# A change to a kernel

A Trainium2 kernel in raw Bass. Each change is traced through the code before it is run; then its result is given, and at the end why.

## The inputs

The reference program's inputs, by name, type and shape:

~~~text
x: float32 [4, 256, 48, 48]
L0_conv_w1: float32 [128, 256, 7, 7]
L0_conv_b1: float32 [128]
L0_conv_w2: float32 [49, 128, 1, 1]
L0_conv_b2: float32 [49]
L0_conv_bn_gamma: float32 [49]
L0_conv_bn_beta: float32 [49]
L0_conv_bn_mean: float32 [49]
L0_conv_bn_var: float32 [49]
L0_ffn_Wr: float32 [256, 8]
L0_ffn_br: float32 [8]
L0_ffn_W1: float32 [8, 256, 512]
L0_ffn_b1: float32 [8, 512]
L0_ffn_W2: float32 [8, 512, 256]
L0_ffn_b2: float32 [8, 256]
L0_ffn_gamma: float32 [256]
L0_ffn_beta: float32 [256]
~~~

## The kernel

This version passes the check below. Parts that the changes do not touch are left out, as marked.

~~~python
from contextlib import ExitStack
import concourse.bass as bass
from concourse import mybir
from concourse.bass import ds
ALU = mybir.AluOpType
ACT = mybir.ActivationFunctionType
F32 = mybir.dt.float32
F32R = mybir.dt.float32r
F16 = mybir.dt.float16
U32 = mybir.dt.uint32
AX = mybir.AxisListType
P = 128
B, C, HH, WW = 4, 256, 48, 48
KS = 7
ROWS = [3, 0, 1, 2, 4, 5, 6]
TAPS = KS * KS
SIDE = HH // 2
IMGS = B * 4
PIX = SIDE * SIDE
N = IMGS * PIX
SB = N // B
CC = C // P
CMID = 128
TR = 4
TT = TR * SIDE
NT = SIDE // TR
BI = IMGS // B
MO = 6
TILES = SIDE // MO
POINTS = [p for a in (1.0, 0.625, 1.5, 0.375, 3.0) for p in (a, -a)] + [0.0]
NP = len(POINTS) + 1
PAIRS = (NP - 2) // 2
ROWT = SIDE * TILES
BW = BI * ROWT
VCOLS = NP * TR * TILES
V_TURNS = CC * NT // 2
OG = 16
W_IN_V = 5
DATA_BITS, TAP_BITS = 11, 14
ATT_SCALE = 1024.0
EPAD = 66
LN_STEPS = 2 * NT + 2
# ... lines 43 to 50 stand in the diff
    def __init__(self, eng, sem, run, per, first=0):
        self.eng, self.sem, self.base, self.n = eng, sem, run * per, first
    def did(self, ins):
        self.n += 1
        ins.then_inc(self.sem, 1)
    def settle(self):
        after(self.eng, self.sem, self.base + self.n)
    def at(self, n):
        assert self.n == n, (self.n, n)
def after(eng, sem, value):
    if isinstance(value, int) and value <= 0:
        return
    eng.wait_ge(sem, value)
# ... lines 64 to 74 left out
def toom_tables():
    import numpy as np
    data, taps, back = np.zeros((NP, NP)), np.zeros((NP, KS)), np.zeros(NP)
# ... lines 78 to 91 left out
        back[k] = 1.0 / (norm * by_data * by_taps)
# ... lines 93 to 111 left out
BROWS = 5
TB = BROWS * SIDE
NB = -(-SIDE // BROWS)
TL = PIX - (NB - 1) * TB
# ... lines 116 to 119 left out
XB = 4
SBANKS, OBANKS = 3, 3
EARLY = IMGS - BI
GROUPS = ((0, EARLY, 8), (EARLY, BI, SIDE))
EARLY_SLOTS = {(7, 0): 4, (7, 1): 4, (8, 0): 4, (8, 1): 4, (9, 0): 3, (9, 1): 3, (10, 0): 3, (10, 1): 3, (11, 0): 3, (11, 1): 2}
LATE_SLOTS = {8: 2, 9: 3, 10: 3, 11: 3}
TURN_AT = {2: 0, 4: 1, 5: 2, 6: 3}
# ... lines 127 to 133 stand in the diff
GW = G0 + max(window(d, h, 0) for d, h in HHS) + P
LO = 64
MAP = NB * TB
FILED = IMGS - 2 * BI
def spread_table():
    import numpy as np
    g = np.zeros((LO + TAPS, len(EDGE) + 1, GW), np.float16)
    for v, w in enumerate([SIDE // 2] + EDGE):
        for ki in range(KS):
            for kj in range(KS):
# ... lines 144 to 150 stand in the diff
    PAIRS_OG = OGS // 2
    U_TURNS = PAIRS_OG * PIECES // 2
# ... lines 153 to 159 stand in the diff
    with ExitStack() as ctx:
        def sb(name, shape, dt):
            return ctx.enter_context(nc.sbuf_tensor(name, shape, dt))
        def ps(name, shape):
            return ctx.enter_context(nc.psum_tensor(name, shape, F32))
        def sem(name):
            return ctx.enter_context(nc.semaphore(name))
        U = sb("U", [P, NP, 2, PIECES, CMID], F16)
        V = sb("V", [P, 2, 2, NP, CC, BI, ROWT], F16)
        xall = sb("xa", [P, XBUFS, NT, C], F32)
# ... lines 170 to 183 stand in the diff
        mx = sb("mx", [TT, BI, NT], F32)
        sm = sb("sm", [TT, BI, NT], F32)
        w2s = E[0:TAPS, 0, 0:CMID]
        w2T = sb("w2T", [CMID, TAPS], F32)
        bnp = sb("bnp", [TAPS, 8], F32)
        brow = sb("brow", [1, NT, TAPS], F32)
        ones = sb("ones", [P, P], F32)
# ... lines 191 to 194 left out
        back_w = sb("back_w", [CMID, 1], F32)
        ydata = work[:, 0:6 * BW]
# ... lines 197 to 202 stand in the diff
        UP = 2 * PIECES * CMID
        def spread_part(flat, at, d, imgs):
            nb, cols = (NB, TB) if d == 0 else (NB - 1, R * SIDE if d < 0 else TB)
            end = at + imgs * nb * cols
            return flat[0:TB, at:end].rearrange("p (n t o) -> p n t o", n=imgs, t=nb), end
        G_COLS = (GW * (len(EDGE) + 1) + 7) // 8 * 8
        G = Uf[0:LO + TAPS, 0:GW * (len(EDGE) + 1)].rearrange("p (v x) -> p v x", x=GW)
        A, ends = [{}, {}], {2: G_COLS}
        for g, (_, imgs, _) in enumerate(GROUPS):
            homes = ((Vf[0], (0, 0)), (Vf[0], (0, 1)), (Vf[0], (-1, 0)), (Uf, (1, 0)), (Uf, (-1, 1)), (Uf, (1, 1)))
# ... lines 213 to 229 stand in the diff
        at = 2 * NB * IMGS
        st2 = small[0][0:TB, at:at + 6 * NB].rearrange("p (t x) -> p t x", t=NB)
        mv2 = small[0][0:TB, at + 6 * NB:at + 8 * NB].rearrange("p (t x) -> p t x", t=NB)
        ve2, nmean2, mhalf2 = (small[0][0:TB, at + k * NB:at + (k + 1) * NB] for k in (8, 9, 10))
        shifts = small[0][:, at + 11 * NB:at + 11 * NB + B]
        sT = small[1][0:NB * 2 * BI, 0:2 * TB].rearrange("p (s x) -> p s x", s=2)
        pM = ps("pM", [P, 3, 512])
        pV = ps("pV", [P, 2, 512])
        pL = ps("pL", [P, 512])
        pA = ps("pA", [P, 2, 512])
        pC = pA[:, 1, :]
# ... lines 241 to 263 left out
        rstd_step = sem("rstd_step1")
# ... lines 265 to 267 left out
        vlo_ready = sem("vlo_ready")
        m_ready = sem("m_ready")
# ... lines 270 to 273 left out
        sm_step = sem("sm_step")
        exp_ready = sem("exp_ready")
        aT_ready = sem("aT_ready")
        ahi_ready = sem("ahi_ready")
        alo_ready = sem("alo_ready")
        at_stored = [sem(f"at_stored{i}") for i in range(2)]
        g_loaded = sem("g_loaded")
        c_loaded = sem("c_loaded")
# ... lines 282 to 288 stand in the diff
        pads_set = sem("pads_set")
# ... lines 290 to 292 left out
        o_ready = sem("o_ready")
        t_step = sem("t_step")
        rstd_step2 = sem("rstd_step2")
        tokens_summed = sem("tokens_summed")
        shifts_summed = sem("shifts_summed")
        mean_step = sem("mean_step")
# ... lines 299 to 305 stand in the diff
            if d:
# ... lines 307 to 326 left out
        def rows_of(t):
            return TB if t < NB - 1 else TL
        def halves(dram, n, tile):
            at = n * PIX
            whole = dram[at:at + (NB - 1) * TB, :].rearrange("(t p) c -> p t c", p=TB)
            return (whole, tile[:, 0:NB - 1, :]), (dram[at + (NB - 1) * TB:at + PIX, :], tile[0:TL, NB - 1, :])
# ... lines 333 to 355 left out
        def normed(b, i):
            return b * SM_STEPS + (NORMED[i] if b < B - 2 else SM_EACH * (i + 1))
# ... lines 358 to 380 left out
        def _(sp):
            def load_x(n):
                s = n % XBUFS
                if n >= XBUFS:
                    sp.wait_ge(v_turned, V_TURNS * (n - XBUFS + 1))
                    sp.wait_ge(xlo_split, n - XBUFS + 1)
                src = xt[n * PIX:(n + 1) * PIX, :].rearrange("(t p) c -> p t c", p=TT)
                sp.dma_start(xa[:, s], src).then_inc(x_loaded[s], 16)
# ... lines 389 to 396 left out
            sp.dma_start(Td[:, :], data_d).then_inc(tab_loaded, 16)
            load_x(1)
            sp.dma_start(Gt[:, :], tap_d).then_inc(tap_loaded, 16)
            sp.dma_start(ident[:, :], ident_d).then_inc(id_loaded, 16)
# ... lines 401 to 405 left out
            sp.dma_start(w2s, w2).then_inc(par_loaded, 16)
            for k, v in enumerate((b2, bn_gamma, bn_beta, bn_mean, bn_var)):
                sp.dma_start(bnp[:, k:k + 1], v).then_inc(par_loaded, 16)
            sp.dma_start(b1s[:, :], b1).then_inc(par_loaded, 16)
# ... lines 410 to 412 left out
            for b in range(B):
                n, last = BI * (b + 1), BI * (b - 1)
# ... lines 415 to 421 left out
            def load_back(n):
                if n >= XB:
                    sp.wait_ge(o_ready, T_SUMS * (n - XB + 1))
                else:
                    sp.wait_ge(m_ready, NP * (B - 1) + X_FREE[n])
                at = n * PIX
                whole = xs_d[at:at + (NB - 1) * TB].rearrange("(t p) a c -> p t (a c)", p=TB)
# ... lines 429 to 467 stand in the diff
            nc.gpsimd.memset(ones[:, :], 1.0).then_inc(set_up, 1)
            nc.gpsimd.memset(E[:, :, NT * TAPS:], 0.0).then_inc(set_up, 1)
            pool.wait_ge(set_up, POOL_SET)
# ... lines 471 to 490 stand in the diff
                pool.wait_ge(t_step, (n + 1) * T_STEPS)
                nc.gpsimd.tensor_tensor(rstd, ve2, mhalf2, ALU.pow).then_inc(rstd_step2, 1)
                pool.wait_ge(rstd_step2, 2 * n + 1)
# ... lines 494 to 499 stand in the diff
            pool.wait_ge(maps_cleared, 1)
            pool.wait_ge(m_ready, NP * (B - 1) + A_FREE)
# ... lines 502 to 506 left out
            pool.wait_ge(m_ready, NP * (B - 1) + NP - 2)
            nc.gpsimd.memset(mhalf2, -0.5).then_inc(set_up2, 1)
            pool.wait_ge(m_ready, NP * B)
# ... lines 510 to 515 left out
        def _(act):
            def normalise_x(n):
                act.wait_ge(rstd_step, 2 * (n + 1))
                for t in range(NT):
                    last = nc.scalar.activation(xa[:, n % XBUFS, t, :], xa[:, n % XBUFS, t, :], ACT.Identity,
                                                bias=shift[:, n % 2, t:t + 1], scale=rstd[:, n % 2, t:t + 1])
                last.then_inc(xn_ready, 1)
# ... lines 523 to 528 left out
            def v_high(m):
                b = m // (BI * V_TURNS)
                act.wait_ge(v_turned, m + 1)
                if b >= 2:
                    act.wait_ge(m_ready, NP * (b - 1))
# ... lines 534 to 537 left out
            def copy_m(b, p):
                act.wait_ge(m_ready, NP * b + 2 * p + 1)
# ... lines 540 to 543 left out
                nc.scalar.activation(msb[:, p % 2, :], pM[:, (NP * b + 2 * p) % 3, 0:BW], ACT.Copy,
                                     scale=BACK[2 * p]).then_inc(m_copied, 1)
            def relu(b, i):
                act.wait_ge(y_step, (b + 1) * Y_STEPS)
                k = ydata[:, i * PIX:(i + 1) * PIX]
                nc.scalar.activation(k, k, ACT.Relu, bias=b1s[:, 0:1], scale=back_w[:, 0:1]).then_inc(k1_ready, 1)
            def exp(b, i):
                act.wait_ge(sm_step, shifted(b, i))
                nc.scalar.activation(E[:, i, 0:NT * TAPS], E[:, i, 0:NT * TAPS], ACT.Exp).then_inc(exp_ready, 1)
            def a_high(b, i):
# ... lines 554 to 556 left out
                if n < FILED and n >= 2:
                    act.wait_ge(at_stored[n % 2], 16 * (n // 2))
# ... lines 559 to 563 left out
            def x_high(n):
                act.wait_ge(xn_ready, n + 1)
# ... lines 566 to 575 stand in the diff
                act.dma_start(rows[:, 0:(NB - 1) * TB].rearrange("q (t p) -> t q p", p=TB),
                              sT[0:(NB - 1) * 2 * BI, b % 2, :]).then_inc(stats_stored[b % 2], 16)
                act.dma_start(rows[:, (NB - 1) * TB:], sT[(NB - 1) * 2 * BI:, b % 2, 0:TL]).then_inc(stats_stored[b % 2], 16)
            def spread_high(items):
                for u in items:
                    act.wait_ge(spread, u + 1)
                    if u == 0:
                        act.wait_ge(m_ready, NP * (B - 1))
                        act.wait_ge(a_zeroed, 2)
                    if u == NE:
                        act.wait_ge(m_ready, NP * B)
# ... lines 587 to 594 left out
            for pair in range(PAIRS_OG):
# ... lines 596 to 605 left out
                if pair == 1:
                    act.wait_ge(w2_turned, 2)
                    nc.scalar.copy(w2T[:, :], pL[:, 0:TAPS]).then_inc(w2_ready, 1)
# ... lines 609 to 636 left out
            spread_high(early_items(NP - 1, 1))
# ... lines 638 to 643 stand in the diff
                    a_high(B - 1, TURN_AT[n])
# ... lines 645 to 650 left out
        def _(dve):
            tt, stt = nc.vector.tensor_tensor, nc.vector.scalar_tensor_tensor
            Et = E[:, :, 0:NT * TAPS].rearrange("p i (t k) -> p i t k", k=TAPS)
            def ln(n):
                i = n % 2
                s = Steps(dve, ln_step, n, LN_STEPS)
                dve.wait_ge(x_loaded[n % XBUFS], 16 * (n // XBUFS + 1))
                for t in range(NT):
                    s.did(nc.vector.bn_stats(st[:, i, t, :], xa[:, n % XBUFS, t, :]))
                s.settle()
                carry(nc, spare[0:1, 0:1])
# ... lines 662 to 670 stand in the diff
                tt(v_out(1, m), v_in(m), v_out(0, m), ALU.subtract).then_inc(vlo_ready, 1)
# ... lines 672 to 724 left out
            def y_end(b, which):
# ... lines 726 to 728 left out
                dve.wait_ge(m_ready, NP * b + k + 1)
                m = tiles_of(pM[:, (NP * b + k) % 3, 0:BW])
                s.did(stt(y[o], m, BACK[k], y[o], ALU.mult, ALU.add))
            def shift_logits(b, i):
                s = Steps(dve, sm_step, b, SM_STEPS, shifted(b, i) - b * SM_STEPS - 3)
                L = l_bank(b, i)[0:TT, 0:NT * TAPS].rearrange("p (t k) -> p t k", t=NT)
                dve.wait_ge(logits_ready, BI * b + i + 1)
                s.did(nc.vector.tensor_reduce(mx[:, i, :], L, AX.X, ALU.max))
                s.settle()
                s.did(nc.vector.tensor_scalar(mx[:, i, :], mx[:, i, :], 0.0, None, ALU.max))
                s.settle()
                after(dve, aT_ready, 2 * (BI * (b - 1) + i + 1))
                s.did(stt(Et[:, i], L, 0.0, mx[:, i, :, None].broadcast_to([TT, NT, TAPS]),
# ... lines 742 to 756 stand in the diff
                for h in range(2):
                    dve.wait_ge(ahi_ready, 2 * n + h + 1)
                    tt(map_to(n, 1, h), map_from(b, i, h), map_to(n, 0, h), ALU.subtract).then_inc(alo_ready, 1)
# ... lines 760 to 785 stand in the diff
                    s.did(nc.vector.bn_aggr(mv2[0:rows, t, :], st2[0:rows, t, :]))
                s.settle()
                after(dve, rstd_step2, 2 * n)
# ... lines 789 to 794 stand in the diff
                    dve.wait_ge(stats_stored[b % 2], 32 * (b // 2))
                nc.vector.tensor_copy(sT[:, b % 2, :], pA[0:NB * 2 * BI, 0, 0:TB]).then_inc(stats_taken, 1)
# ... lines 797 to 828 left out
            for b in range(B):
                for k in range(NP):
                    m = V_TURNS * BI * (b + 1) + 2 * k
                    if b < B - 1:
# ... lines 833 to 838 stand in the diff
                    if k % 2 == 0 and k > 0:
# ... lines 840 to 864 left out
            spread_low(early_items(NP - 1, 1))
# ... lines 866 to 875 stand in the diff
                if n < BI:
# ... lines 877 to 896 stand in the diff
                n, c, g = v_place(m)
                if m % V_TURNS == 0:
                    pe.wait_ge(xn_ready, n + 1)
                if m >= 2:
                    pe.wait_ge(vlo_ready, m - 1)
                for r in range(2):
                    last = nc.tensor.matmul(v_in(m)[:, :, r * TR * TILES:(r + 1) * TR * TILES],
                                            xa[:, n % XBUFS, 2 * g + r, c * P:(c + 1) * P], Td[:, :],
                                            start=True, stop=True)
                last.then_inc(v_turned, 1)
            def turn_u(u):
# ... lines 908 to 912 left out
                for z in range(2):
                    piece = 2 * (u % U_PAIR) + z
                    c, row = piece // KS, ROWS[piece % KS]
                    for a in range(2):
                        last = nc.tensor.matmul(u_in(u)[:, z, :, a * OG:(a + 1) * OG],
                                                wst[2 * pair + a][:, row * C + c * P:row * C + (c + 1) * P],
                                                Gs[:, pair % 2, :], start=True, stop=True)
                last.then_inc(u_turned, 1)
# ... lines 921 to 924 left out
            def product(b, k, piece, hi_u, hi_v, start, stop):
                c, d = piece // KS, ROWS[piece % KS] - KS // 2
                first, end = TILES * max(0, -d), TILES * min(SIDE, SIDE - d)
# ... lines 928 to 952 left out
            def logits(b, i):
# ... lines 954 to 960 left out
                L = l_bank(b, i)[0:TT, 0:NT * TAPS]
# ... lines 962 to 988 left out
            for pair in range(PAIRS_OG):
# ... lines 990 to 995 left out
                if pair == 0:
                    pe.wait_ge(bn_step, BN_STEPS)
                    nc.tensor.transpose(pL[:, 0:TAPS], w2s, ident[0:TAPS, 0:TAPS]).then_inc(w2_turned, 1)
                    nc.tensor.transpose(pL[0:1, P:P + TAPS], bnp[:, 0:1], ident[0:TAPS, 0:TAPS]).then_inc(w2_turned, 1)
            pe.wait_ge(w2_ready, 2)
            pe.wait_ge(u_ready, U_TURNS)
            def spread_taps(u):
# ... lines 1003 to 1006 left out
                for w in range(k * slot, (k + 1) * slot):
# ... lines 1008 to 1011 left out
                    last = nc.tensor.matmul(spread_banks[u % SBANKS][:, o:o + imgs * nb], G[:, v, at:at + P],
                                            aT[g][0:LO + TAPS, :, first:first + nb], start=True, stop=True)
                last.then_inc(spread, 1)
            def attend(n):
                pe.wait_ge(x_back[n % XB], 32 * (n // XB + 1))
                g = 0 if n < EARLY else 1
# ... lines 1018 to 1024 stand in the diff
                        for k, (d, a, x) in enumerate(terms):
                            ki, ko = rows_of(t + d), rows_of(t) if d >= 0 else R * SIDE
                            last = nc.tensor.matmul(
                                pM[0:ko, (T_SUMS * n + u) % OBANKS, (t % 2) * C:(t % 2 + 1) * C],
                                A[g][d, a][0:ki, n - GROUPS[g][0], t if d >= 0 else t - 1, 0:ko], X[n % XB][0:ki, x, t + d, :],
                                start=(k == 0), stop=(k == len(terms) - 1))
                    last.then_inc(o_ready, 1)
            def turn_stats(b):
                pe.wait_ge(rstd_step2, 2 * BI * (b + 1))
                if b > 0:
                    pe.wait_ge(stats_taken, b)
                nc.tensor.transpose(pA[0:NB * 2 * BI, 0, 0:TB], rs[:, b].rearrange("p t w i -> p (t w i)"),
                                    ident[0:TB, 0:TB]).then_inc(stats_turned, 1)
            def sum_tokens(n):
                pe.wait_ge(rstd_step2, 2 * (n + 1))
                for c in range(CC):
# ... lines 1041 to 1050 stand in the diff
                                 start=True, stop=True).then_inc(shifts_summed, 1)
            for b in range(B):
                for k in range(NP):
                    for c in range(CC):
# ... lines 1055 to 1065 stand in the diff
                        if b == B - 1:
                            for u in early_items(k, c):
# ... lines 1068 to 1076 left out
            for n in range(IMGS):
                if n == EARLY:
                    pe.wait_ge(alo_spread, NU)
# ... lines 1080 to 1087 stand in the diff
                    pe.wait_ge(alo_ready, 2 * IMGS)
                for u in late_items(n):
                    spread_taps(u)
                if n in STATS_AT:
# ... lines 1092 to 1098 stand in the diff
FB = FH // P
CAPACITY = float(-(-N * 5 // (4 * EXPERTS)))
CT = 3
CN = CT * P
CHUNKS = SB // CN
JB = TOPK * FB
R_STEPS = 21
TBUFS = CHUNKS
NBUFS = CHUNKS
AHEAD = 4
HBUFS, GBUFS = 3, JB
# ... lines 1110 to 1117 left out
def ffn_phase(nc, mean, consts, t_d, stat_d, ew1, eb1, ew2, eb2, gamma, beta, out):
    ident, wrs, brs = consts
    with ExitStack() as ctx:
        def sb(name, shape, dt):
            return ctx.enter_context(nc.sbuf_tensor(name, shape, dt))
        def sem(name):
            return ctx.enter_context(nc.semaphore(name))
        ones = sb("ones3", [P, P], F32)
# ... lines 1126 to 1158 left out
        mv = sb("mv3", [P, CT, 2], F32)
        ve = sb("ve3", [P, CT], F32)
        rstd = sb("rstd3", [P, CT], F32)
        mhalf = sb("mhalf3", [P, CT], F32)
        xs = sb("xs", [P, TBUFS, 2, CT], F32)
# ... lines 1164 to 1166 left out
        pT = ctx.enter_context(nc.psum_tensor("pT", [P, CC, 512], F32))
        pH = ctx.enter_context(nc.psum_tensor("pH", [P, HBUFS, 512], F32))
        pY = ctx.enter_context(nc.psum_tensor("pY", [P, CT, 512], F32))
# ... lines 1170 to 1577 left out
        def _(pe):
# ... lines 1579 to 1610 left out
            def layer1(b, m):
# ... lines 1612 to 1615 left out
                for j in range(JB):
# ... lines 1617 to 1622 left out
                    for i, (c, w, x) in enumerate(terms):
                        last = nc.tensor.matmul(pH[:, (JB * m + j) % HBUFS, 0:CN], w[:, k, c, f * P:(f + 1) * P], x[:, s, c, :],
                                                start=(i == 0), stop=(i == len(terms) - 1))
                    last.then_inc(h_ready, 1)
            def layer2(b, m):
# ... lines 1628 to 1632 left out
                for t in range(CT):
# ... lines 1634 to 1637 left out
                    for i, (j, g, w) in enumerate(terms):
                        last = nc.tensor.matmul(pY[:, t, 0:C], g[:, s, j, t * P:(t + 1) * P],
                                                w[:, j // FB, j % FB, :],
                                                start=False, stop=(i == len(terms) - 1))
                    last.then_inc(y_ready, 1)
# ... lines 1643 to 1656 left out
def program(nc, xt, w1g, b1, w2, b2, bn_gamma, bn_beta, bn_mean, bn_var, wr, br, ew1, eb1, ew2, eb2,
# ... lines 1658 to 1663 stand in the diff
        def sb(name, shape):
            return ctx.enter_context(nc.sbuf_tensor(name, shape, F32))
# ... lines 1666 to 1672 stand in the diff
    import numpy as np
# ... lines 1674 to 1711 left out
~~~

## The check

Each version is built for the chip and then run in the instruction-level simulator with its race detector on. The run must end, and the outputs must be finite and agree with the reference within bounds. A version can fail by a data race, a semaphore race, a deadlock, NaN or inf, wrong values, a read of memory that it has not written, or a refusal by the build. The simulator fills memory that was never written with NaN and refuses most reads of bytes that still belong to an earlier tile.

## Change 1, to the kernel above

~~~diff
--- before.py
+++ after.py
@@ -43,8 +43,9 @@
 LN_SLOT = {1: 1, 3: 2, 7: 3, 9: 4}
 SPLIT_SLOT = {0: 0, 3: 1, 5: 2, 9: 3}
 Y_STEPS = 2 + 8 * (PAIRS - 1) + 2
-SHIFTED, NORMED, SM_STEPS = (3, 6, 13, 20), (10, 17, 24, 28), 28
-SM_EACH = 7
+SHIFTED, NORMED, SM_STEPS = (3, 6, 16, 26), (13, 23, 33, 40), 40
+SM_EACH = 10
+CENTRE = TAPS // 2
 BN_STEPS = 5
 SIG_STEPS = 7
 class Steps:
@@ -127,7 +128,9 @@
 STATS_AT = {8: 0, 11: 1, 14: 2}
 SHIFTS = 64
 T_SUMS = (NB + 1) // 2
-T_STEPS = T_SUMS + 2 * NB + 2
+T_STEPS = 2 * NB + 2
+TSB = 4
+ADDED = 2
 def window(d, h, w):
     return TB * d - SIDE * (h - R) - (w - R)
 G0 = -min(window(d, h, SIDE - 1) for d, h in HHS)
@@ -144,7 +147,7 @@
                 if 0 <= w + kj - R < SIDE:
                     g[[ki * KS + kj, LO + ki * KS + kj], v, SIDE * ki + kj + G0] = 1
     return g
-def mix_phase(nc, xt, w1g, b1, w2, b2, bn_gamma, bn_beta, bn_mean, bn_var, ident_d, spread_d, data_d, tap_d, xs_d, attn_d, t_d, stat_d,
+def mix_phase(nc, xt, w1g, b1, w2, b2, bn_gamma, bn_beta, bn_mean, bn_var, ident_d, spread_d, data_d, tap_d, xs_d, attn_d, ln_d, t_d, stat_d,
               mean, ident, const_loads):
     PIECES = CC * KS
     OGS = CMID // OG
@@ -153,7 +156,7 @@
     U_PAIR = PIECES // 2
     MAGS_FIRST, MAGS_THEN = (1, 4), (1, 3)
     LN_AT, NORM_AT, SCALE_AT = 0, 2, 5
-    XHI_AT, XLO_AT = 1, 2
+    XHI_AT, XLO_AT, LN_BACK_AT = 1, 2, 5
     XBUFS = 3
     POOL_SET = 3
     BACK = [float(v) for v in toom_tables()[2]]
@@ -170,14 +173,16 @@
         xa = xall[0:TT]
         work = sb("work", [P, 12 * BW + 2 * MAP], F32)
         E = sb("E", [TT, BI, NT * TAPS + EPAD - TAPS], F32)
-        xs = sb("xs1", [TT, 2, NT, 2, C], F16)
+        xs_all = sb("xs1", [P, 2 * NT * 2 * C], F16)
+        xs = xs_all[0:TT, :].rearrange("p (s t a c) -> p s t a c", s=2, t=NT, a=2)
         spare = sb("spare", [1, 1], F32)
         Td = sb("Td", [TT, VCOLS], F32)
         Gt = sb("Gt", [OG * KS, NP * OG], F32)
         st = sb("st", [TT, 2, NT, 6], F32)
         mv = sb("mv", [TT, 2, NT, 2], F32)
         ve = sb("ve", [TT, 2, NT], F32)
-        nmean = sb("nmean1", [TT, 2, NT], F32)
+        nmean = sb("nmean1", [TT, IMGS, NT], F32)
+        sized = sb("sized", [TT, IMGS, NT], F32)
         shift = sb("shift1", [TT, 2, NT], F32)
         rstd = sb("rstd", [TT, 2, NT], F32)
         mhalf = sb("mhalf", [TT, NT], F32)
@@ -197,6 +202,14 @@
         sd = work[:, 6 * BW:10 * BW].rearrange("p (a s n) -> p a s n", a=2, s=2)
         msb = work[:, 10 * BW:12 * BW].rearrange("p (a n) -> p a n", a=2)
         aTs = work[0:TAPS, 12 * BW:].bitcast(F16).rearrange("p (i a n) -> p i a n", i=2, a=2)
+        at = 12 * BW
+        ln_rows = work[0:IMGS * NT, at:at + 2 * TT].rearrange("p (w x) -> p w x", w=2)
+        at += 2 * TT
+        ln_whole = work[0:(NB - 1) * IMGS, at:at + 2 * TB].rearrange("p (w x) -> p w x", w=2)
+        at += 2 * TB
+        ln_short = work[0:IMGS, at:at + 2 * TL].rearrange("p (w x) -> p w x", w=2)
+        at += 2 * TL
+        lnT = work[0:TB, at:at + 2 * NB * IMGS].rearrange("p (w x) -> p w x", w=2)
         Uf = U[:, :, :, :, :].rearrange("p k a z n -> p (k a z n)")
         Vf = [V[:, s].rearrange("p b k c i n -> p (b k c i n)") for s in range(2)]
         xf = xall[:, :, :, :].rearrange("p s t c -> p (s t c)").bitcast(F16)
@@ -213,17 +226,18 @@
             for k, (flat, part) in enumerate(homes):
                 home = (0, 0, 0, 2, 2, 2)[k] if g == 0 else 3
                 A[g][part], ends[home] = spread_part(flat if g == 0 else Vf[1], ends.get(home, 0), part[0], imgs)
-        ts_ = Vf[1][0:TB, ends[3]:ends[3] + 4 * NB * C].bitcast(F32).rearrange("p (s t c) -> p s t c", s=2, t=NB)
+        ts_ = [tile[0:TB, h + 2 * s * NB * C:h + 2 * (s + 1) * NB * C].bitcast(F32).rearrange("p (t c) -> p t c", t=NB)
+               for tile, h in ((xs_all, 0), (Vf[1], ends[3])) for s in range(TSB // 2)]
         aT = [xf[:, 0:EARLY * MAP].rearrange("p (i x) -> p i x", i=EARLY),
               Uf[:, ends[2]:ends[2] + BI * MAP].rearrange("p (i x) -> p i x", i=BI)]
         at = 5 * UP + G_COLS
         assert ends[2] + BI * MAP <= at and G_COLS <= UP
         XT = 2 * NB * C
-        xr = Uf[0:TB, at + 2 * XT:at + 4 * XT].bitcast(F32).rearrange("p (s t c) -> p s t c", s=2, t=NB)
+        acc = Uf[0:TB, at + 2 * XT:at + 4 * XT].bitcast(F32).rearrange("p (s t c) -> p s t c", s=2, t=NB)
         X_HOMES = [at, at + XT, (NP - 3) * UP, (NP - 2) * UP]
         X = [Uf[0:TB, h:h + XT].rearrange("p (t a c) -> p a t c", a=2, t=NB) for h in X_HOMES]
         X_rows = [Uf[0:TB, h:h + XT].rearrange("p (t x) -> p t x", t=NB) for h in X_HOMES]
-        G_FREE, A_FREE, XR_FREE, X_FREE = 1, 6, -(-(at + 4 * XT) // UP), [-(-(h + XT) // UP) for h in X_HOMES]
+        G_FREE, A_FREE, X_FREE = 1, 6, [-(-(h + XT) // UP) for h in X_HOMES]
         assert at + 4 * XT <= (NP - 3) * UP
         small = [Uf[:, (NP - 3 + s) * UP + XT:(NP - 2 + s) * UP].bitcast(F32) for s in range(2)]
         rs = small[0][0:TB, 0:2 * NB * IMGS].rearrange("p (b t w i) -> p b t w i", b=B, t=NB, w=2)
@@ -282,7 +296,15 @@
         at_loaded = sem("at_loaded")
         maps_cleared = sem("maps_cleared")
         map_pads = sem("map_pads")
-        xr_loaded = [sem(f"xr_loaded{s}") for s in range(2)]
+        size_step = sem("size_step")
+        ln_turned = sem("ln_turned")
+        ln_taken = sem("ln_taken")
+        ln_stored = sem("ln_stored")
+        ln_loaded = sem("ln_loaded")
+        ln_back = sem("ln_back")
+        ln_ready = sem("ln_ready")
+        t_made = sem("t_made")
+        acc_step = sem("acc_step")
         x_back = [sem(f"x_back{s}") for s in range(XB)]
         a_zeroed = sem("a_zeroed")
         set_up2 = sem("set_up2")
@@ -299,7 +321,7 @@
         stats_turned = sem("stats_turned")
         stats_taken = sem("stats_taken")
         stats_stored = [sem(f"stats_stored{s}") for s in range(2)]
-        t_stored = [sem(f"t_stored{s}") for s in range(2)]
+        t_stored = [sem(f"t_stored{s}") for s in range(TSB)]
         ITEMS = [(g, d, h, k) for g, (_, _, slot) in enumerate(GROUPS) for d, h in HHS for k in range(SIDE // slot)]
         NU, NE = len(ITEMS), sum(EARLY_SLOTS.values())
         def blocks_of(d, h):
@@ -429,39 +451,34 @@
                 sp.dma_start(X_rows[n % XB][:, 0:NB - 1], whole).then_inc(x_back[n % XB], 16)
                 sp.dma_start(X_rows[n % XB][0:TL, NB - 1], xs_d[at + (NB - 1) * TB:at + PIX].rearrange("p a c -> p (a c)")
                              ).then_inc(x_back[n % XB], 16)
-            def load_x(n):
-                if n >= 2:
-                    sp.wait_ge(t_step, (n - 2) * T_STEPS + T_SUMS)
-                else:
-                    sp.wait_ge(m_ready, NP * (B - 1) + XR_FREE)
-                for src, dst in halves(xt, n, xr[:, n % 2]):
-                    sp.dma_start(dst, src).then_inc(xr_loaded[n % 2], 16)
+            sp.wait_ge(ln_taken, 2)
+            sp.dma_start(ln_d.rearrange("w (r p) -> r w p", p=TT), ln_rows).then_inc(ln_stored, 16)
             for s in range(2):
                 sp.wait_ge(at_stored[s], 16 * FILED // 2)
             sp.wait_ge(maps_cleared, 1)
             for hl in range(2):
                 sp.dma_start(aT[0][hl * LO:hl * LO + TAPS, 0:FILED, :],
                              attn_d[:, hl, :].rearrange("k (i x) -> k i x", i=FILED)).then_inc(at_loaded, 16)
+            sp.wait_ge(ln_stored, 16)
+            images = ln_d.rearrange("w (n x) -> n w x", x=PIX)
+            for w in range(2):
+                sp.dma_start(ln_whole[:, w], images[:, w, 0:(NB - 1) * TB].rearrange("n (t p) -> t n p", p=TB)).then_inc(ln_loaded, 16)
+            sp.dma_start(ln_short, images[:, :, (NB - 1) * TB:]).then_inc(ln_loaded, 16)
             sp.wait_ge(m_ready, NP * (B - 1) + G_FREE)
             sp.dma_start(G[:, :, :], spread_d).then_inc(g_loaded, 16)
             for s in range(2):
                 sp.wait_ge(xs_stored[s], 16 * IMGS // 2)
-            for n in range(2):
-                load_back(n)
-            for n in range(2):
-                load_x(n)
-            for n in range(2, XB):
+            for n in range(XB):
                 load_back(n)
             for dst, src in const_loads:
                 sp.dma_start(dst, src).then_inc(c_loaded, 16)
             for n in range(IMGS):
-                if n + 2 < IMGS:
-                    load_x(n + 2)
                 if n + XB < IMGS:
                     load_back(n + XB)
             for s in range(2):
                 sp.wait_ge(stats_stored[s], 32 * B // 2)
-                sp.wait_ge(t_stored[s], 16 * 2 * IMGS // 2)
+            for s in range(TSB):
+                sp.wait_ge(t_stored[s], 32 * IMGS // TSB)
         @block.gpsimd
         def _(pool):
             nc.gpsimd.memset(mhalf[:, :], -0.5).then_inc(set_up, 1)
@@ -471,20 +488,26 @@
             def rsqrt(n):
                 if n >= 2:
                     pool.wait_ge(xn_ready, n - 1)
+                after(pool, size_step, 2 * n)
                 pool.wait_ge(ln_step, (n + 1) * LN_STEPS)
                 nc.gpsimd.tensor_tensor(rstd[:, n % 2], ve[:, n % 2], mhalf[:, :], ALU.pow).then_inc(rstd_step, 1)
                 pool.wait_ge(rstd_step, 2 * n + 1)
-                nc.gpsimd.tensor_tensor(shift[:, n % 2], nmean[:, n % 2], rstd[:, n % 2],
+                nc.gpsimd.tensor_tensor(shift[:, n % 2], nmean[:, n], rstd[:, n % 2],
                                         ALU.mult).then_inc(rstd_step, 1)
+                nc.gpsimd.tensor_tensor(sized[:, n], ve[:, n % 2], rstd[:, n % 2], ALU.mult).then_inc(size_step, 1)
+                pool.wait_ge(size_step, 2 * n + 1)
+                nc.gpsimd.tensor_tensor(sized[:, n], sized[:, n], ones[0:TT, 0:NT], ALU.add).then_inc(size_step, 1)
             rsqrt(0)
             rsqrt(1)
             rsqrt(2)
             pool.wait_ge(bn_step, 1)
+            pool.wait_ge(size_step, 6)
             nc.gpsimd.tensor_tensor(bnp[:, 6:7], bnp[:, 5:6], mhalf[0:TAPS, 0:1], ALU.pow).then_inc(bn_rstd, 1)
             for n in range(3, IMGS):
                 rsqrt(n)
                 if n == BI:
                     pool.wait_ge(u_turned, U_TURNS)
+                    pool.wait_ge(size_step, 2 * (n + 1))
                     nc.gpsimd.memset(aTs[:, :, :, MAP - SIDE * NB + NB - 1:MAP:NB], 0.0).then_inc(map_pads, 1)
             def scale(n):
                 rstd, shift = rs[:, n // BI, :, 0, n % BI], rs[:, n // BI, :, 1, n % BI]
@@ -494,6 +517,7 @@
                 nc.gpsimd.tensor_tensor(shift, nmean2, rstd, ALU.mult).then_inc(rstd_step2, 1)
             def clear(g, part):
                 nc.gpsimd.memset(A[g][part][:, :, :, 0:(BROWS - R) * SIDE], 0.0).then_inc(a_zeroed, 1)
+            pool.wait_ge(size_step, 2 * IMGS)
             pool.wait_ge(xlo_split, IMGS)
             pool.wait_ge(v_turned, V_TURNS * IMGS)
             nc.gpsimd.memset(aT[0][32:LO], 0.0).then_inc(maps_cleared, 1)
@@ -566,10 +590,27 @@
                 if n >= 2:
                     act.wait_ge(xs_stored[n % 2], 16 * (n // 2))
                 nc.scalar.copy(xs[:, n % 2, :, 0, :], xa[:, n % XBUFS]).then_inc(xhi_split, 1)
+            def evict(n):
+                if n == 0:
+                    act.wait_ge(ln_ready, 2)
+                    act.wait_ge(m_ready, NP * B)
+                if n >= TSB:
+                    act.wait_ge(t_stored[n % TSB], 32 * (n // TSB))
+                    act.wait_ge(t_step, (n - TSB + 1) * T_STEPS)
+                    if n - TSB < ADDED * BI:
+                        act.wait_ge(tokens_summed, n - TSB + 1)
+                    else:
+                        act.wait_ge(acc_step, NB * (n - TSB - ADDED * BI + 1))
+                for t in range(NB):
+                    rows, at = rows_of(t), t * IMGS + n
+                    if t % 2 == 0:
+                        act.wait_ge(o_ready, T_SUMS * n + t // 2 + 1)
+                    nc.scalar.activation(ts_[n % TSB][0:rows, t, :], pM[0:rows, (T_SUMS * n + t // 2) % OBANKS, t % 2 * C:(t % 2 + 1) * C],
+                                         ACT.Identity, bias=lnT[0:rows, 1, at:at + 1], scale=lnT[0:rows, 0, at:at + 1]).then_inc(t_made, 1)
             def store(n):
-                act.wait_ge(t_step, n * T_STEPS + T_SUMS)
-                for dst, src in halves(t_d, n, ts_[:, n % 2]):
-                    act.dma_start(dst, src).then_inc(t_stored[n % 2], 16)
+                act.wait_ge(t_made, NB * (n + 1))
+                for dst, src in halves(t_d, n, ts_[n % TSB]):
+                    act.dma_start(dst, src).then_inc(t_stored[n % TSB], 16)
             def store_stats(b):
                 act.wait_ge(stats_taken, b + 1)
                 rows = stat_d[2 * b:2 * b + 2, :].rearrange("w (i x) -> (w i) x", i=BI)
@@ -638,6 +679,7 @@
             for i in range(BI):
                 relu(B - 1, i)
             for n in range(IMGS):
+                evict(n)
                 store(n)
                 spread_high(late_items(n))
                 if n in TURN_AT:
@@ -662,9 +704,9 @@
                 for t in range(NT):
                     s.did(nc.vector.bn_aggr(mv[:, i, t, :], st[:, i, t, :]))
                 s.settle()
-                after(dve, rstd_step, 2 * n - 2)
+                after(dve, size_step, 2 * n - 2)
                 s.did(nc.vector.tensor_scalar(ve[:, i, :], mv[:, i, :, 1], 1e-6, None, ALU.add))
-                s.did(nc.vector.tensor_scalar(nmean[:, i, :], mv[:, i, :, 0], -1.0, None, ALU.mult))
+                s.did(nc.vector.tensor_scalar(nmean[:, n, :], mv[:, i, :, 0], -1.0, None, ALU.mult))
                 s.at(LN_STEPS)
             def v_low(m):
                 dve.wait_ge(vhi_ready, m + 1)
@@ -742,15 +784,23 @@
                           ALU.max, ALU.subtract))
                 s.at(shifted(b, i) - b * SM_STEPS)
             def normalise(b, i):
-                s = Steps(dve, sm_step, b, SM_STEPS, normed(b, i) - b * SM_STEPS - 4)
-                dve.wait_ge(exp_ready, BI * b + i + 1)
+                n = BI * b + i
+                s = Steps(dve, sm_step, b, SM_STEPS, normed(b, i) - b * SM_STEPS - 7)
+                dve.wait_ge(size_step, 2 * (n + 1))
+                s.did(nc.vector.reciprocal(mx[:, i, :], sized[:, n, :]))
+                dve.wait_ge(exp_ready, n + 1)
                 s.did(nc.vector.tensor_reduce(sm[:, i, :], Et[:, i], AX.X, ALU.add))
                 s.settle()
+                s.did(stt(sm[:, i, :], sm[:, i, :], 1.0 / ATT_SCALE, sized[:, n, :], ALU.mult, ALU.mult))
+                s.settle()
                 s.did(nc.vector.reciprocal(sm[:, i, :], sm[:, i, :]))
                 s.settle()
-                s.did(nc.vector.tensor_scalar(sm[:, i, :], sm[:, i, :], ATT_SCALE, None, ALU.mult))
-                s.settle()
                 s.did(tt(Et[:, i], Et[:, i], sm[:, i, :, None].broadcast_to([TT, NT, TAPS]), ALU.mult))
+                s.settle()
+                centre = Et[:, i, :, CENTRE]
+                s.did(stt(centre, mx[:, i, :], -ATT_SCALE, centre, ALU.mult, ALU.add))
+                s.settle()
+                s.did(nc.vector.tensor_scalar(centre, centre, ATT_SCALE, None, ALU.add))
                 s.at(normed(b, i) - b * SM_STEPS)
             def a_low(b, i):
                 n = BI * b + i
@@ -760,26 +810,12 @@
             def x_low(n):
                 dve.wait_ge(xhi_split, n + 1)
                 tt(xs[:, n % 2, :, 1, :], xa[:, n % XBUFS], xs[:, n % 2, :, 0, :], ALU.subtract).then_inc(xlo_split, 1)
-            def sums(n):
+            def statistics(n):
                 s = Steps(dve, t_step, n, T_STEPS)
-                dve.wait_ge(xr_loaded[n % 2], 32 * (n // 2 + 1))
-                if n >= 2:
-                    dve.wait_ge(t_stored[n % 2], 32 * (n // 2))
-                    dve.wait_ge(tokens_summed, n - 1)
-                for u in range(T_SUMS):
-                    dve.wait_ge(o_ready, T_SUMS * n + u + 1)
-                    rows, end = rows_of(2 * u), min(2 * u + 2, NB)
-                    s.did(nc.vector.scalar_tensor_tensor(
-                        ts_[0:rows, n % 2, 2 * u:end, :].rearrange("p t c -> p (t c)"),
-                        pM[0:rows, (T_SUMS * n + u) % OBANKS, 0:(end - 2 * u) * C], 1.0 / ATT_SCALE,
-                        xr[0:rows, n % 2, 2 * u:end, :].rearrange("p t c -> p (t c)"), ALU.mult, ALU.add))
-                s.at(T_SUMS)
-            def statistics(n):
-                s = Steps(dve, t_step, n, T_STEPS, T_SUMS)
-                s.settle()
                 for t in range(NB):
                     rows = rows_of(t)
-                    s.did(nc.vector.bn_stats(st2[0:rows, t, :], ts_[0:rows, n % 2, t, :]))
+                    dve.wait_ge(t_made, NB * n + t + 1)
+                    s.did(nc.vector.bn_stats(st2[0:rows, t, :], ts_[n % TSB][0:rows, t, :]))
                 s.settle()
                 for t in range(NB):
                     rows = rows_of(t)
@@ -789,6 +825,34 @@
                 s.did(nc.vector.tensor_scalar(ve2[:, :], mv2[:, :, 1], 1e-5, None, ALU.add))
                 s.did(nc.vector.tensor_scalar(nmean2[:, :], mv2[:, :, 0], -1.0, None, ALU.mult))
                 s.at(T_STEPS)
+            def accumulate(n):
+                b, i = n // BI, n % BI
+                s = Steps(dve, acc_step, n - ADDED * BI, NB)
+                s.settle()
+                dve.wait_ge(rstd_step2, 2 * n + 1)
+                if n == ADDED * BI:
+                    dve.wait_ge(m_ready, NP * B)
+                for t in range(NB):
+                    rows = rows_of(t)
+                    to, t_, r = acc[0:rows, b - ADDED, t, :], ts_[n % TSB][0:rows, t, :], rs[0:rows, b, t, 0, i:i + 1]
+                    if i == 0:
+                        s.did(nc.vector.tensor_scalar(to, t_, r, None, ALU.mult))
+                    else:
+                        s.did(stt(to, t_, r, to, ALU.mult, ALU.add))
+                s.at(NB)
+            def take_ln():
+                for s in range(2):
+                    dve.wait_ge(at_stored[s], 16 * FILED // 2)
+                dve.wait_ge(ln_turned, 1)
+                for w, factor in enumerate((1.0 / ATT_SCALE, -1.0)):
+                    nc.vector.tensor_scalar(ln_rows[:, w], pV[0:IMGS * NT, 0, w * TT:(w + 1) * TT], factor, None,
+                                            ALU.mult).then_inc(ln_taken, 1)
+            def take_ln_back():
+                dve.wait_ge(ln_back, 1)
+                back = pV[:, 1, 0:2 * NB * IMGS].rearrange("p (w x) -> p w x", w=2)
+                whole = (NB - 1) * IMGS
+                nc.vector.tensor_copy(lnT[0:TL], back[0:TL]).then_inc(ln_ready, 1)
+                nc.vector.tensor_copy(lnT[TL:TB, :, 0:whole], back[TL:TB, :, 0:whole]).then_inc(ln_ready, 1)
             def take_stats(b):
                 dve.wait_ge(stats_turned, b + 1)
                 if b >= 2:
@@ -833,6 +897,10 @@
                         v_low(m)
                     if k == 0 and b > 0:
                         y_end(b - 1, 1)
+                    if b == B - 1 and k == 0:
+                        take_ln()
+                    if b == B - 1 and k == LN_BACK_AT:
+                        take_ln_back()
                     first = early_items(k, 0) if b == B - 1 else ()
                     if b == B - 1 and 1 <= k <= BI:
                         shift_logits(b - 1, k - 1)
@@ -866,10 +934,11 @@
             nc.vector.memset(mv2[96:TB, NB - 1, :], 0.0).then_inc(pads_set, 1)
             dve.wait_ge(pads_set, 1)
             for n in range(IMGS):
-                sums(n)
                 if 1 <= n <= BI:
                     normalise(B - 1, n - 1)
                 statistics(n)
+                if n > ADDED * BI:
+                    accumulate(n - 1)
                 spread_low(late_items(n))
                 if n in TURN_AT:
                     a_low(B - 1, TURN_AT[n])
@@ -877,20 +946,22 @@
                     shift_logits(B - 1, n)
                 if n in STATS_AT:
                     take_stats(STATS_AT[n])
+            accumulate(IMGS - 1)
             take_stats(B - 1)
             means = mean[:, :].rearrange("p (c b) -> p c b", c=CC)
-            dve.wait_ge(tokens_summed, IMGS)
+            dve.wait_ge(tokens_summed, ADDED * BI + B - ADDED)
             dve.wait_ge(shifts_summed, B)
-            nc.vector.tensor_reduce(mean[:, :], pC[:, 0:CC * IMGS].rearrange("p (g i) -> p g i", i=BI), AX.X,
-                                    ALU.add).then_inc(mean_step, 1)
+            summed = pC[:, 0:CC * IMGS].rearrange("p (c b i) -> p c b i", c=CC, i=BI)
+            nc.vector.tensor_reduce(means[:, :, 0:ADDED], summed[:, :, 0:ADDED], AX.X, ALU.add).then_inc(mean_step, 1)
+            nc.vector.tensor_copy(means[:, :, ADDED:], summed[:, :, ADDED:, 0]).then_inc(mean_step, 1)
             nc.vector.tensor_reduce(shifts, pC[:, SHIFTS:SHIFTS + NB * IMGS].rearrange("p (b x) -> p b x", b=B),
                                     AX.X, ALU.add).then_inc(mean_step, 1)
-            dve.wait_ge(mean_step, 2)
+            dve.wait_ge(mean_step, 3)
             nc.vector.tensor_tensor(means, means, shifts[:, None, :].broadcast_to([P, CC, B]),
                                     ALU.add).then_inc(mean_step, 1)
-            dve.wait_ge(mean_step, 3)
+            dve.wait_ge(mean_step, 4)
             nc.vector.tensor_scalar(mean[:, :], mean[:, :], 1.0 / SB, None, ALU.mult).then_inc(mean_step, 1)
-            dve.wait_ge(mean_step, 4)
+            dve.wait_ge(mean_step, 5)
         @block.tensor
         def _(pe):
             def turn_v(m):
@@ -1018,7 +1089,7 @@
                 for u in range(T_SUMS):
                     e = T_SUMS * n + u - OBANKS
                     if e >= 0:
-                        pe.wait_ge(t_step, e // T_SUMS * T_STEPS + e % T_SUMS + 1)
+                        pe.wait_ge(t_made, e // T_SUMS * NB + min(2 * (e % T_SUMS) + 2, NB))
                     for t in range(2 * u, min(2 * u + 2, NB)):
                         terms = [(d, a, x) for d in (0, -1, 1) if 0 <= t + d < NB
                                  for a, x in ((0, 0), (0, 1), (1, 0))]
@@ -1041,10 +1112,33 @@
                     at = c * IMGS + n
                     for t in range(NB):
                         rows = rows_of(t)
-                        last = nc.tensor.matmul(pC[:, at:at + 1], ts_[0:rows, n % 2, t, c * P:(c + 1) * P],
+                        last = nc.tensor.matmul(pC[:, at:at + 1], ts_[n % TSB][0:rows, t, c * P:(c + 1) * P],
                                                 rs[0:rows, n // BI, t, 0, n % BI:n % BI + 1],
                                                 start=(t == 0), stop=(t == NB - 1))
                 last.then_inc(tokens_summed, 1)
+            def sum_added(b):
+                pe.wait_ge(acc_step, NB * BI * (b - ADDED + 1))
+                for c in range(CC):
+                    at = c * IMGS + BI * b
+                    for t in range(NB):
+                        rows = rows_of(t)
+                        last = nc.tensor.matmul(pC[:, at:at + 1], acc[0:rows, b - ADDED, t, c * P:(c + 1) * P], ones[0:rows, 0:1],
+                                                start=(t == 0), stop=(t == NB - 1))
+                last.then_inc(tokens_summed, 1)
+            def turn_ln():
+                pe.wait_ge(size_step, 2 * IMGS)
+                pe.wait_ge(vlo_ready, V_TURNS * IMGS)
+                for w, numbers in enumerate((sized, nmean)):
+                    last = nc.tensor.transpose(pV[0:IMGS * NT, 0, w * TT:(w + 1) * TT], numbers[:, :, :].rearrange("p n t -> p (n t)"),
+                                               ident[0:TT, 0:TT])
+                last.then_inc(ln_turned, 1)
+            def turn_ln_back():
+                pe.wait_ge(ln_loaded, 48)
+                for w in range(2):
+                    at = w * NB * IMGS
+                    nc.tensor.transpose(pV[0:TB, 1, at:at + (NB - 1) * IMGS], ln_whole[:, w], ident[0:(NB - 1) * IMGS, 0:(NB - 1) * IMGS])
+                    last = nc.tensor.transpose(pV[0:TL, 1, at + (NB - 1) * IMGS:at + NB * IMGS], ln_short[:, w], ident[0:IMGS, 0:IMGS])
+                last.then_inc(ln_back, 1)
             def sum_shifts(b):
                 at = SHIFTS + NB * BI * b
                 nc.tensor.matmul(pC[:, at:at + NB * BI].rearrange("p (t i) -> p t i", t=NB), ones[0:TB, :], rs[:, b, :, 1, :],
@@ -1055,11 +1149,14 @@
                         if b < B - 1:
                             turn_v(V_TURNS * BI * (b + 1) + 2 * k + c)
                         conv(b, k, c)
+                        if b == B - 1 and c == 0 and k in (0, LN_BACK_AT):
+                            (turn_ln_back if k else turn_ln)()
                         if b == B - 1 and c == 0 and 2 <= k < 2 + BI:
                             turn_a(b - 1, k - 2)
                         if b == B - 1 and (k, c) == min(EARLY_SLOTS):
                             pe.wait_ge(g_loaded, 16)
                             pe.wait_ge(at_loaded, 32)
+                            pe.wait_ge(ln_ready, 2)
                             pe.wait_ge(alo_ready, 2 * EARLY)
                             pe.wait_ge(sm_step, shifted(b - 1, BI - 1))
                             pe.wait_ge(vlo_ready, V_TURNS * IMGS)
@@ -1080,8 +1177,10 @@
                 attend(n)
                 if n < BI:
                     logits(B - 1, n)
-                if n > 0:
+                if 0 < n <= ADDED * BI:
                     sum_tokens(n - 1)
+                if n == ADDED * BI + BI + 2:
+                    sum_added(ADDED)
                 if n in TURN_AT:
                     turn_a(B - 1, TURN_AT[n])
                 if n == min(LATE_SLOTS):
@@ -1092,7 +1191,7 @@
                     turn_stats(STATS_AT[n])
                 if n > BI and n % BI == 2:
                     sum_shifts(n // BI - 1)
-            sum_tokens(IMGS - 1)
+            sum_added(B - 1)
             sum_shifts(B - 1)
             turn_stats(B - 1)
 EXPERTS, TOPK, FH = 8, 2, 512
@@ -1658,6 +1757,7 @@
             gamma, beta, ident_d, spread_d, data_d, tap_d, out):
     xs_d = nc.dram_tensor("xs_scratch", (N, 2, C), F16, kind="Internal").ap()
     attn_d = nc.dram_tensor("attn_scratch", (TAPS, 2, FILED * MAP), F16, kind="Internal").ap()
+    ln_d = nc.dram_tensor("ln_scratch", (2, N), F32, kind="Internal").ap()
     t_d = nc.dram_tensor("t_scratch", (N, C), F32, kind="Internal").ap()
     stat_d = nc.dram_tensor("stat_scratch", (2 * B, SB), F32, kind="Internal").ap()
     with ExitStack() as ctx:
@@ -1666,7 +1766,7 @@
         mean = sb("mean", [P, CC * B])
         consts = ident, wrs, brs = sb("ident", [P, P]), sb("wrs", [P, CC, EXPERTS]), sb("brs", [1, EXPERTS])
         const_loads = [(wrs[:, :, :], wr.rearrange("(c p) e -> p c e", p=P)), (brs[:, :], br)]
-        mix_phase(nc, xt, w1g, b1, w2, b2, bn_gamma, bn_beta, bn_mean, bn_var, ident_d, spread_d, data_d, tap_d, xs_d, attn_d, t_d, stat_d,
+        mix_phase(nc, xt, w1g, b1, w2, b2, bn_gamma, bn_beta, bn_mean, bn_var, ident_d, spread_d, data_d, tap_d, xs_d, attn_d, ln_d, t_d, stat_d,
                   mean, ident, const_loads)
         ffn_phase(nc, mean, consts, t_d, stat_d, ew1, eb1, ew2, eb2, gamma, beta, out)
 def kernel(**inputs):
~~~

### Trace

1. Hunks in diff order:
 - Softmax constants: SHIFTED, NORMED, SM_STEPS=40, SM_EACH=10, CENTRE=24.
 - T_STEPS=2·5+2=12, TSB=4, ADDED=2. `ln_d` argument, LN_BACK_AT=5.
 - `xs_all` takes 128 partitions at the same bytes per partition. `nmean` grows to 16 images and `sized` is new.
 - Views `ln_rows`, `ln_whole`, `ln_short`, `lnT` in `work` after 12·BW.
 - `ts_` becomes four slots, `xr` becomes `acc`. New semaphores.
 - SP: x loads removed, `ln_d` round trip added. Pool: `sized`. ACT: `evict`.
 - DVE: `normalise`, `statistics`, `accumulate`, `take_ln`, `take_ln_back`, final means. PE: `sum_added`, `turn_ln`, `turn_ln_back`, `t_made` waits.

2. Algebra. With s=sqrt(ve), `sized`=s+1. `normalise` gives 1024·A/(s+1) and adds 1024−1024/(s+1) at the centre. `evict` multiplies by `sized`/1024 and adds the mean (−1·nmean). So t = A·xn + s·xn + mean = A·xn + x. `spread_table` numbers taps ki·KS+kj, so 24 is (3,3). `ROWS` permutes the convolution pieces only. Centre entries stay at or below about 1024, which fits fp16 hi plus lo. Values agree.

3. Step counts. `normalise` does reciprocal, reduce, stt, reciprocal, tt, stt, tensor_scalar: 7. `shift_logits` does 3. Interleaved order: 3, 6, 13, 16, 23, 26, 33, 40, each matching SHIFTED or NORMED. For the last two batches, 10·i+3 and 10·(i+1). `statistics` does 5+5+2=12. The asserts hold. Lines defining `shifted` are left out.

4. Does the reciprocal into `mx[:, i]` race with the stt that reads `mx[:, i]`? In batch 3, `shift_logits(3,n)` ends an iteration and `normalise(3,n)` opens the next. The write comes before `dve.wait_ge(exp_ready, ...)`, and no wait on the stt's own increment stands between. Both are on VectorE. The hazard is write-after-read, both operands run over the same lanes, and the Trainium skill calls that queue strict FIFO and says a next op starts only when the pipe empties. Its stale-data warning concerns read-after-write, and it also notes that an unheld next op starts earlier. That leaves a residual risk, but the older read should precede the younger write. The later read of `mx` follows three `settle` calls.

5. Can ACT's `exp` wait now be met wrongly, with `sm_step` running on to base+4? Increments come from one in-order engine, and base+3 is the stt's. The wait is a ≥, so an overshoot is harmless.

6. Pool `rsqrt(n)`. `sized[:, n]` reads rstd after `rstd_step` 2n+1, and its second write waits `size_step` 2n+1. The next rstd use waits `after(pool, size_step, 2 * n)`. DVE rewrites `ve[n%2]` after size_step ≥ 2n−2, which is image n−2 complete. `nmean[:, n]` is written once per image. `ones` is set before POOL_SET. Each pool operand stays on the same partitions.

7. `work` space: 192+240+192+160=784 columns of 1200. On the first 49 partitions the former owner is `aTs`. `take_ln` waits both `at_stored` at 64, and SP waits the same before loading `ln_whole`. Maps with n ≥ FILED=8 are not filed. Closed by those waits.

8. Layout. `ln_rows` row n·6+t, column p is token n·576+96t+p, matching "(r p)" with r=96. `ln_whole` row t·16+n has 64 rows of 120. `ln_short` has 16 rows of 96. Transposes put them at columns t·16+n, and `evict` reads `t * IMGS + n`. The 2-D against 3-D DMA shapes have equal counts, as `store_stats` has with sides exchanged. `lnT` rows 96–119 get only t<4, and t=4 reads 96 rows. `ln_loaded` reaches 48.

9. PSUM `pV`. `turn_ln` waits vlo_ready ≥ 96, so the last V reads are over, and no `turn_v` runs in b=3. Bank 0 is read by DVE after `ln_turned`, bank 1 after `ln_back`. Early spreading at (7,0) waits `ln_ready` 2. Definitions of `l_bank` and `spread_banks` are left out.

10. Could the round trip deadlock? PE at (3,0) finishes conv, then waits pool and DVE events of b=2. DVE at k=0 waits `ln_turned`. SP then needs `maps_cleared`, which needs xlo_split 16 and v_turned 96. These were already required by `at_loaded` at k=7, though the need is now at k=5, and the split schedule is partly unseen. Images 12–15 are loaded and turned for b=2, so nothing printed makes it circular.

11. `ts_` slots. Each is 2560 fp16. Slots 0 and 1 take 5120 of 6144 in `xs_all`. Are the xs stores finished? `evict(0)` waits `o_ready`; PE had waited `x_back`, which SP issues after both `xs_stored` waits. Slots 2 and 3 occupy the old `ts_` range, after m_ready 48.

12. Reuse. evict(4) waits t_stored[0] ≥32, t_step ≥12, tokens_summed ≥1. evict(11): tokens_summed ≥8, given by `sum_tokens(7)` at PE n=8. evict(12): acc_step ≥5, from `accumulate(8)` at DVE n=9. evict(15): acc_step ≥20, from `accumulate(11)` at DVE n=12. None needs a later event.

13. `pM` banks. attend(1), u=0: e=0 waits t_made ≥2; u=2: e=2 waits min(6,5)=5. The last trip: e=44 waits 14·5+5=75. ACT evicts t=4 from bank u=2, columns 0–255. DVE no longer touches these banks.

14. The removed `sums` also carried waits on `t_stored` and `tokens_summed`; they move to `evict`. `statistics(n)` waits t_made ≥5n+t+1. Its `st2` rewrite follows the previous trip's settle after bn_aggr. `ve2` keeps `after(dve, rstd_step2, 2 * n)`.

15. `acc` lies in the old `xr` bytes. First write waits m_ready 48 and rstd_step2 17. Later trips settle acc_step, so the in-place stt is ordered. `sum_added(2)` at n=14 waits 20 and `sum_added(3)` waits 40, the total. tokens_summed ends at 8+2=10, the waited value. Means read all four columns for b<2 and column 0 for b≥2; the unwritten columns are skipped. mean_step runs 3, 4, 5.

16. ACT/DVE/PE tail, n=1: DVE `normalise(3,0)` needs exp(3,0), which needs shift(3,0) from DVE n=0; evict(1) needs attend(1), which needs evict(0). No cycle. The exp placement itself is left out.

17. SBUF growth is 336+384=720 bytes per partition. The full total cannot be formed from the printed lines. Operand rules: Identity with per-partition scale and bias from SBUF, fp32 transposes and start partition 96 are all ordinary.

18. Weighing. No fault follows from the printed lines. The riskiest new access is the early write to `mx`, held by VectorE's in-order queue alone; next is the reuse of `xs_all`, closed by the `xs_stored` waits before `load_back`. The forecast is a pass, with a data race on `mx` as the main alternative.

Verdict before the run: it passes the check (chance of passing: 73 in 100).

### Result

The version failed with a data race.

~~~text
RaceCondition: Single-core race (core 0)
WRITE(mx) without proper synchronization with prior op READ(mx) which is DVE instruction #630, but this WRITE is only synchronized with DVE instructions through #629.
Prior Instruction I-2501 : DVE TensorScalarPtr wait:S[aT_ready]>=10 out=[dt.float32@E_set:[[1244, 96], [1, 294]]] in=[dt.float32@pL_set:[[512, 96], [1, 294]], 0, dt.float32@mx_set:[[24, 96], [1, 6], [0, 49]]] op0=AluOpType.max reverse0=False op1=AluOpType.subtract reverse1=False apply_transpose=False is_tensor_scalar_addr=False is_scalar_tensor_tensor=True is_tensor_tensor_scan=False negate_second_output=False  update:S[sm_step]++1
Current Instruction I-2503 : DVE Reciprocal wait:S[size_step]>=18 out=[dt.float32@mx_set:[[24, 96], [1, 6]]] in=[dt.float32@sized_set+48:[[96, 96], [1, 6]]]  update:S[sm_step]++1
~~~

## Trying a fix

Step 4 names this pair: I-2501, the `stt` that reads `mx` (DVE #630), and I-2503, the early reciprocal, synchronized only through #629. Queue order is not accepted. Waiting on `exp_ready` first supplies the order, since `exp` waits for that `stt`'s `sm_step` count.

~~~diff
--- before.py
+++ after.py
@@ -788,6 +788,6 @@
                 s = Steps(dve, sm_step, b, SM_STEPS, normed(b, i) - b * SM_STEPS - 7)
                 dve.wait_ge(size_step, 2 * (n + 1))
+                dve.wait_ge(exp_ready, n + 1)
                 s.did(nc.vector.reciprocal(mx[:, i, :], sized[:, n, :]))
-                dve.wait_ge(exp_ready, n + 1)
                 s.did(nc.vector.tensor_reduce(sm[:, i, :], Et[:, i], AX.X, ALU.add))
                 s.settle()
~~~

The reciprocal now follows `exp(b, i)`, which waited on `sm_step` at `shifted(b, i)`, so the old read of `mx` is complete. Its increment stays seventh from the end, so every count holds, and the wait moves ahead of the reciprocal alone, whose increment `exp` does not need, so no new cycle arises. No space changes. The remaining risk is a second fault behind the first, in the tail, the `ln_d` round trip or the left-out bank definitions. Chance of passing: 77 in 100.

The patched version failed with a data race.

~~~text
RaceCondition: Single-core race (core 0)
READ(U) without proper synchronization with prior op WRITE(U) which is Pool instruction #113, but this READ is only synchronized with Pool instructions through #112.
Prior Instruction I-464 :  PL TensorTensor wait:S[rstd_step2]>=31 out=[dt.float32@U_set+17535:[[21504, 120], [8, 5]]] in=[dt.float32@U_set+17613:[[21504, 120], [1, 5]], dt.float32@U_set+17531:[[21504, 120], [8, 5]]] op=AluOpType.mult  update:S[rstd_step2]++1
Current Instruction I-7429 :  PE Matmult out=[dt.float32@pA_set+636:[[1024, 128], [1, 20]]] in=[dt.float32@U_set+17532:[[21504, 120], [8, 5], [1, 4]], dt.float32@ones_set:[[128, 120], [1, 128]]] start_tensor_calc=True stop_tensor_calc=True tile_size=(128, 128) tile_position=(0, 0)  update:S[shifts_summed]++1
~~~

### A second try, on top of the first

The `mx` race is gone, so the first cause held; a second race that it hid now shows. I-464 is `scale(15)`'s second `tensor_tensor` into `rs` in `U` (Pool #113), which makes `rstd_step2` 32. I-7429 is the matmul of `sum_shifts(3)`: `pA` 636 is bank 1, column 64 + 60. It is ordered only through #112, because `sum_added(3)` waits on `acc_step`, and `accumulate(15)` waited on `rstd_step2` for 31. The change replaced `sum_tokens(IMGS - 1)`, whose wait for 32 had covered it; `turn_stats(3)` waits for 32 only afterwards. For b=2, `accumulate(11)` likewise waits itself for 23 of 24, and `turn_stats(2)`, earlier at n=14, waits for all 24. `sum_shifts` must own the wait, `2 * BI * (b + 1)`, which covers every call.

~~~diff
--- before.py
+++ after.py
@@ -1141,4 +1141,5 @@
                 last.then_inc(ln_back, 1)
             def sum_shifts(b):
+                pe.wait_ge(rstd_step2, 2 * BI * (b + 1))
                 at = SHIFTS + NB * BI * b
                 nc.tensor.matmul(pC[:, at:at + NB * BI].rearrange("p (t i) -> p t i", t=NB), ones[0:TB, :], rs[:, b, :, 1, :],
~~~

The counts asked for are 8, 16, 24 and 32, so both halves of `rs` for the batch precede the matmul. The first three are already waited for by earlier PE calls, and `turn_stats(3)` needs 32 right after, so no cycle is added. No tile or step count changes. What remains is a late fault in the closing means or the following phase; the message stands near the end of `mix_phase`, so little is left there. Chance of passing: 86 in 100.

The patched version passed the check.

The check confirms both patches together. The first, run alone, failed by the second race; the second was not run alone. The patched version was not run on a chip. They cure both faults by adding true order. The first orders more than its fault asks: the reciprocal now follows `exp` as well as the `stt`. In the second try "must own the wait" is too strong: `turn_stats(B - 1)` placed before `sum_shifts(B - 1)` would also give that order.

## Why change 1 failed

Before the change `normalise` never wrote `mx`. With it, batches 0 and 1 stay covered by settles in the steps between; `SM_EACH` leaves no `sm_step` step between the two in batches 2 and 3.

The second rule: a wait does not cover what the producer does after the increment that it counts, so image 15's first `rstd_step2` step says nothing of its second.

For the first fault, harm on a chip is unclear: the Trainium skill's PSUM page calls VectorE's queue strict FIFO, and the stale data that its VectorE page measures come from read-after-write, but that page also says that an unheld op starts earlier.

The trace in hindsight. Step 4 found the pair and the missing wait, then closed it with "the older read should precede the younger write". It took queue order for what the checker accepts, though the printed `shift_logits` and `normalise` settle between VectorE ops that share a tile. Its count for the later read of `mx` is also off, without harm: four `settle` calls, not three, stand between the reciprocal and the centre stt. It also looked only at batch 3. Step 3's own formulas, 10·i+3 then 10·(i+1), show the same adjacency in batch 2, where the run failed.

Step 14 listed the waits lost with `sums` but not those lost with the `sum_tokens` calls. Step 15 followed `sum_added` for its own data and did not ask what `sum_shifts` after it had relied on. The run of the first try showed that second race, and the patched version closes it. Step 18's claim that no fault follows is false twice.

To carry over. When a change writes a scratch tile that a preceding op reads or writes, even on the same engine as here on VectorE, find the wait or explicit drain that covers that access in every batch's order. When calls are removed, check which later reads and writes relied on their waits, to the last increment.
